# A change to a kernel

A Trainium2 kernel in raw Bass. Each change is traced through the code before it is run; then its result is given, and at the end why.

## The inputs

From the reference program:

~~~python
kernel_name = 'mk_seq_preln_d1_jaxref_r8_d3a063'
~~~

The reference program's inputs, by name, type and shape:

~~~text
L0_attn_hidden_states: float32 [16, 256, 128]
L0_attn_attn_norm_w: float32 [128]
L0_attn_Wq: float32 [128, 64]
L0_attn_Wk: float32 [128, 64]
L0_attn_Wv: float32 [128, 128]
L0_attn_Wg: float32 [128, 128]
L0_attn_Wgk1: float32 [128, 16]
L0_attn_Wgk2: float32 [16, 64]
L0_attn_bgk2: float32 [64]
L0_attn_gnorm_w: float32 [32]
L0_attn_Wo: float32 [128, 128]
L0_attn_mlp_norm_w: float32 [128]
L0_attn_W_gate: float32 [128, 352]
L0_attn_W_up: float32 [128, 352]
L0_attn_W_down: float32 [352, 128]
L0_ffn_ew: float32 [6, 3]
L0_ffn_act_w: float32 [6]
L0_ffn_We: float32 [20, 128, 128]
L0_ffn_be: float32 [20, 128]
L0_ffn_Wq: float32 [6, 128, 128]
L0_ffn_Wk: float32 [6, 128, 128]
L0_ffn_Wv: float32 [6, 128, 128]
L0_ffn_Wo: float32 [6, 128, 128]
L0_ffn_ln_g: float32 [128]
L0_ffn_ln_b: float32 [128]
~~~

## The kernel

This version passes the check below. Parts that the changes do not touch are left out, as marked.

~~~python
from contextlib import ExitStack
import numpy as np
import concourse.bass as bass
from concourse import mybir
ALU = mybir.AluOpType
ACT = mybir.ActivationFunctionType
AX_X = mybir.AxisListType.X
F32 = mybir.dt.float32
F32R = mybir.dt.float32r
U32 = mybir.dt.uint32
P = 128
D = 128
BATCH, T = 16, 256
TILES = BATCH * T // P
LN_EPS, RMS_EPS, FFN_LN_EPS = 1e-5, 1e-6, 1e-6
GH, DK, DV, CHUNK = 4, 16, 32, 64
QK = GH * DK
GATE_NORM = 16.0
RANK = 16
MLP = 352
MT = 3
MROWS = [128, 128, MLP - 256]
TPI = 4
TOK = TPI * P
ITERS = TILES // TPI
BPI = TOK // T
NODES, MAX_PREV, EDGES = 6, 5, 20
H, DH = 8, 16
PAIRS = H // 2
KT = T // P
LIVE = 4
STEPS = NODES * LIVE
GROUPS = BATCH // LIVE
GCOL = 4
VW = 32
PARTS = 3
ROWS = PARTS * 32
UNITS = PAIRS * KT
AT = dict(pv1=2, qk=8, rawT=11, v=14, ctxT=14, proj=17, pv0=23, a_raw=5, a_qk=11, a_v=23, a_ctxT=14, a_node=23, d_ctx=11, f0=23, a_f=5)
S_LEAD, MAX_LEAD, EXP_LEAD = 3, 2, 1
PROBS = 2
PE_SWAP = 0
SBANK = (0, 1, 7)
ACT_UNITS = (1, 3, 6)
STACK_DMAS = PARTS * 3
def graph():
    out, at = [], 0
    for c in range(NODES):
        n = min(c + 1, MAX_PREV)
        s = c - n
        out.append(dict(e=(at + n - 1, at, at + n // 2), src=(c - 1, s, s + n // 2)))
        at += n
    return out
GRAPH = graph()
LOGS = "natural_log_exp_and_others"
GATE_BANK, UP_BANK = (6, 7, 6), (6, 7, 7)
class Event:
    def __init__(self, sem, place, events):
        self.sem, self.place, self.events = sem, place, events
    def at(self, n):
        return n * self.events + self.place
C_ID, C_CUM, C_MASK, C_MEAN, C_HEAD, C_STATE, C_END = 0, 128, 256, 768, 896, 900, 1028
def constants():
    c = np.zeros((P, C_END), np.float32)
    i = np.arange(P)
    c[:, C_ID:C_ID + P] = np.eye(P)
    causal = (i[:, None] <= i[None, :]) & (i[:, None] // CHUNK == i[None, :] // CHUNK)
    c[:, C_CUM:C_CUM + P] = causal
    c[:, C_MASK:C_MASK + GH * P] = np.tile(causal, (1, GH))
    c[:, C_MEAN:C_MEAN + P] = (i[:, None] // DV == i[None, :] // DV) / DV
    r = np.arange(QK)
    c[:QK, C_HEAD:C_HEAD + GH] = r[:, None] // DK == np.arange(GH)[None, :]
    c[:QK, C_STATE:C_STATE + P] = r[:, None] // DK == i[None, :] // DV
    return c
def build(nc, a, consts, out):
    ds = bass.ds
    with ExitStack() as ctx:
        def sb(name, shape, dt=F32):
            return ctx.enter_context(nc.sbuf_tensor(name, shape, dt))
        def sem(name):
            return ctx.enter_context(nc.semaphore(name))
        bank = [ctx.enter_context(nc.psum_tensor(f"bank{n}", [P, 512], F32)) for n in range(8)]
        def quads(n):
            return bank[n][:, :].rearrange("p (t d) -> p t d", t=4)
# ... lines 85 to 92 left out
        xT = sb("xT", [P, TILES * P])
# ... lines 94 to 100 left out
        one_col = sb("one_col", [P, 1])
        cols = sb("cols", [P, 3])
        w_res = sb("w_res", [P, NODES, D])
        w_fold = sb("w_fold", [P, NODES, 3, D])
        w_out = sb("w_out", [P, NODES, D])
        bcol = sb("bcol", [P, NODES, 3])
        nb5 = sb("nb5", [P, D])
        lng = sb("lng", [P, 2, D])
        scal = sb("scal", [P, NODES * 4])
        kz = [sb(f"kz{b}", [ROWS, H, T], F32R) for b in range(LIVE)]
        qs = [sb(f"qs{b}", [ROWS, PAIRS, T], F32R) for b in range(LIVE)]
        hl = [sb(f"hl{n}", [P, 2, 2 * T], F32R) for n in range(2)]
        parts = nc.dram_tensor("parts", (LIVE, P, 2, 2 * T), F32, kind="Internal").ap()
        UW = 16900
        region = sb("region", [P, UW])
        def carver():
            at = [0]
            def carve(*dims, rows=P):
                n = int(np.prod(dims))
                v = region[0:rows, at[0]:at[0] + n]
                at[0] += n
                assert at[0] <= UW, at[0]
                if len(dims) == 2:
                    v = v.rearrange("p (a b) -> p a b", a=dims[0])
                elif len(dims) == 3:
                    v = v.rearrange("p (a b c) -> p a b c", a=dims[0], b=dims[1])
                return v
            return carve, at
        carve, _ = carver()
# ... lines 130 to 171 left out
        carve, at = carver()
        at[0] = 0
# ... lines 174 to 176 left out
        weT = carve(2, 3 * D)
        be_rows = carve(D, rows=EDGES)
        beT = carve(EDGES)
        bprod = carve(NODES, 4)
        wgk1 = carve(RANK)
        wgk1T = carve(P, rows=RANK)
        wgk2 = carve(QK, rows=RANK)
        nb5w = carve(D)
        carve, _ = carver()
        x0T = carve(LIVE, T)
        node = carve(LIVE, NODES - 1, T)
        vaug = [carve(KT, H * VW) for _ in range(LIVE)]
        prob = [carve(2, T) for _ in range(PROBS)]
        probT = carve(H, KT * T)
        raw = carve(2 * T)
        rec = carve(KT * H)
        ctxc = carve(KT, D)
        qk = [carve(2 * T) for _ in range(2)]
        ctxT = [carve(T) for _ in range(2)]
        mx = [carve(UNITS, 2) for _ in range(2)]
        fy = carve(KT, D)
        fst = carve(KT, 6)
        fmv = carve(KT)
        fsm = carve(3, KT)
        fve = carve(KT)
        fr = carve(KT)
        frt = carve(3, KT)
        def names(text):
            return {n: sem(n) for n in text.split()}
        def chain(name, events):
            one, events = sem(name), events.split()
            return {e: Event(one, k + 1, len(events)) for k, e in enumerate(events)}
        L = names("x_in const_in wa_in gk_in wo_in mlp_in cols_in nodew_in scal_in ln_in")
        S = names("wz_ok wa_ok wfirst_ok we_t we_c fold_ps fold_ok be_t be_c "
                  "bias_w w_out_ok am0 eps_ok one_ok zero_ok prep_a prep_d")
        A = names("xn_ok h_ok hT_ps hT_ok z_ps b_ps eb_ok q_ps k_ps qe_ok ke_ok qbd_ok "
# ... lines 213 to 215 left out
        B = names("qk_ps v_ps2 qk_ok hi_ok lo_ok vals_ok s_ps max_ok exp_ok pT_ps pT_act pT_dve pv_ok "
# ... lines 217 to 229 left out
        stored = [sem(f"stored{n}") for n in range(2)]
        stacked = [sem(f"stacked{b}") for b in range(LIVE)]
        x0_in = [sem(f"x0_in{b}") for b in range(LIVE)]
        x_d = a["L0_attn_hidden_states"].rearrange("b t d -> (b t) d").rearrange("(n p) d -> p n d", p=P)
        out_d = out.rearrange("b t d -> (b t) d").rearrange("(n t p) d -> n p t d", t=KT, p=P)
        def col(v):
            return v.rearrange("(d a) -> d a", a=1)
        def slots(eng, body):
            for n in range(-1, 3):
                body(*(m if m >= 0 else None for m in (n + 1, n, n - 1, n - 2)))
            with eng.Fori(3, ITERS - 1) as n:
                body(n + 1, n, n - 1, n - 2)
            for n in range(ITERS - 1, ITERS + 2):
                body(*(m if m < ITERS else None for m in (n + 1, n, n - 1, n - 2)))
        LAST = STEPS * GROUPS
        def node_slots(eng, body, tail=4):
            def run(base, m):
                def step(off):
                    k = m - off
                    if isinstance(base, int):
                        n = base * STEPS + k
                        if n < 0 or n >= LAST:
                            return None
                        return Step(n // STEPS, n % STEPS)
                    return Step(base + k // STEPS, k % STEPS)
                body(step)
            for m in range(tail):
                run(0, m)
            with eng.Fori(0, GROUPS - 1) as i:
                for m in range(tail, tail + STEPS):
                    run(i, m)
            for m in range(tail, tail + STEPS):
                run(GROUPS - 1, m)
        class Step:
            def __init__(self, it, m):
                self.it, self.m, self.c, self.b = it, m, m // LIVE, m % LIVE
                self.n2 = m % 2
            def count(self, per=1, plus=0):
                return self.it * (STEPS * per) + (self.m * per + plus)
            def number(self):
                return self.count()
            def nodes(self):
                return self.it * ((NODES - 1) * LIVE) + min(self.m + 1, (NODES - 1) * LIVE)
            def finals(self):
                return self.it * LIVE + max(0, self.m + 1 - (NODES - 1) * LIVE)
            def back(self, k):
                if self.m >= k:
                    return Step(self.it, self.m - k)
                if isinstance(self.it, int) and self.it == 0:
                    return None
                return Step(self.it - 1, self.m - k + STEPS)
            def stacks(self):
                return self.it * (16 * STACK_DMAS * NODES) + 16 * STACK_DMAS * (self.c + 1)
        def ahead(step, u):
            return step(2 - u // UNITS), u % UNITS
        def score_bank(s, u):
            return bank[SBANK[(s.m * UNITS + u) % len(SBANK)]]
        def copy_unit(eng, x, u):
            pr, qt = u // KT, u % KT
            eng.wait_ge(B["pT_ps"], x.count(UNITS, u + 1))
            last = x.back(1)
            if last is not None and u in (0, 1, UNITS // 2, UNITS // 2 + 1):
                eng.wait_ge(B["pv_ok"], last.count(2, 2 * u // UNITS + 1))
            to = probT[:, 2 * pr:2 * pr + 2, :].rearrange("p h (k q) -> p h k q", k=KT)[:, :, :, qt * P:(qt + 1) * P]
            src = bank[2 + u % 2][:, :].rearrange("p (h k q) -> p h k q", h=2, k=KT)
            if u in ACT_UNITS:
                eng.activation(to, src, ACT.Copy).then_inc(B["pT_act"], 1)
            else:
                eng.tensor_copy(to, src).then_inc(B["pT_dve"], 1)
        def copies(s, upto, eng):
            mine = [u for u in range(UNITS) if (u in ACT_UNITS) == (eng == "act")]
            return s.count(len(mine), sum(u < upto for u in mine))
        def update(bb, c):
            at = (bb * 2 + c // 2) * D
            return bank[[3, 1][c % 2]][0:QK, at:at + D]
        block = ctx.enter_context(nc.Block())
        @block.sync
        def _(sp):
# ... lines 308 to 326 left out
            def phase(step):
                s = step(0)
                if s is None:
                    return
                if isinstance(s.it, int) and s.it == 0 and s.m < LIVE:
                    sp.wait_ge(S["zero_ok"], s.b + 1)
                sp.wait_ge(B["lo_ok"], s.count(1, 1))
                sp.dma_start(parts[s.b], hl[s.n2][:, :, :].bitcast(F32)).then_inc(stored[s.n2], 16)
                sp.wait_ge(stored[s.n2], s.it * (16 * STEPS // 2) + 16 * (s.m // 2 + 1))
                for blk in range(PARTS):
                    kp, qp = blk % 2, blk // 2
                    rows = blk * 32
                    for odd in range(2):
                        src = parts[s.b, :, kp, 0:T].rearrange("(j s r) t -> s r j t", j=PAIRS, s=2)[odd]
                        sp.dma_start(kz[s.b][rows + 16 * odd:rows + 16 * odd + 16, odd::2, :].bitcast(F32), src)\
                            .then_inc(stacked[s.b], 16)
                    src = parts[s.b, :, qp, T:2 * T].rearrange("(j r) t -> r j t", j=PAIRS)
                    sp.dma_start(qs[s.b][rows:rows + 32, :, :].bitcast(F32), src).then_inc(stacked[s.b], 16)
            node_slots(sp, phase)
        @block.gpsimd
        def _(pool):
# ... lines 348 to 353 left out
            pool.memset(eps_col[:, :], RMS_EPS).then_inc(S["eps_ok"], 1)
            pool.memset(one_col[:, :], 1.0).then_inc(S["one_ok"], 1)
            pool.wait_ge(S["prep_a"], 1)
            pool.wait_ge(S["prep_d"], 1)
            pool.memset(am, 0.0).then_inc(S["am0"], 1)
            def first(f, i, k, j):
# ... lines 360 to 363 left out
                if i is not None:
                    if k is not None:
                        pool.wait_ge(A["x2_ok"].sem, A["x2_ok"].at(k))
                    pool.wait_ge(A["h_ok"], i + 1)
                    pool.tensor_tensor(xn, hh, xs.unsqueeze(2).to_broadcast([P, TPI, D]), ALU.mult).then_inc(A["xn_ok"], 1)
                if k is not None:
                    pool.wait_ge(A["rstd2_ok"].sem, A["rstd2_ok"].at(k))
                    pool.tensor_tensor(nn, x2, rr2.unsqueeze(2).to_broadcast([P, TPI, D]), ALU.mult).then_inc(A["n_ok"], 1)
                if k is not None:
                    tiles = xall[:, ds(TPI * k, TPI), :]
                    pool.tensor_tensor(tiles, x2, tiles, ALU.add).then_inc(A["res_ok"], 1)
            slots(pool, first)
            pool.wait_ge(A["xT_ok"], ITERS)
            for b in range(LIVE):
                v = vaug[b].rearrange("p k (h w) -> p k h w", w=VW)
                pool.memset(v[:, :, :, DH + 1:], 0.0)
                pool.memset(v[:, :, :, DH:DH + 1], 1.0).then_inc(B["vones"], 1)
            pool.memset(fy, 0.0).then_inc(B["fy_free"], 1)
            for b in range(LIVE):
                pool.dma_start(x0T[:, b, :], xT[:, T * b:T * b + T]).then_inc(x0_in[b], 16)
            def phase(step):
                z = step(4)
                if z is not None and z.c < NODES - 1:
                    z = None
                if z is not None:
                    f = z.it * LIVE + z.b
                    tiles = xall[:, ds(f * KT, KT), :]
                    pool.wait_ge(B["fbn"].sem, B["fbn"].at(f))
                    pool.tensor_tensor(fsm[:, 0, :], fst[:, :, 1], fst[:, :, 4], ALU.add)
                    pool.tensor_tensor(fsm[:, 1, :], fst[:, :, 1], fst[:, :, 4], ALU.subtract)
                    pool.tensor_tensor(fsm[:, 2, :], fst[:, :, 2], fst[:, :, 5], ALU.add).then_inc(B["fsm"].sem, 1)
                    pool.wait_ge(B["fsm"].sem, B["fsm"].at(f))
                    pool.tensor_tensor(fsm[:, 1, :], fsm[:, 1, :], fsm[:, 1, :], ALU.mult)
                    pool.tensor_scalar(fmv, fsm[:, 0, :], 0.5, None, ALU.mult)
                    pool.tensor_scalar(fsm[:, 2, :], fsm[:, 2, :], 4.0 / D, 4.0 * FFN_LN_EPS, ALU.mult, ALU.add).then_inc(B["fsd"].sem, 1)
                    pool.wait_ge(B["fsd"].sem, B["fsd"].at(f))
                    pool.tensor_tensor(fve, fsm[:, 2, :], fsm[:, 1, :], ALU.add).then_inc(B["fve_ok"].sem, 1)
                    pool.wait_ge(B["fra"].sem, B["fra"].at(f))
                    pool.tensor_tensor(frt[:, 0, :], fr, fr, ALU.mult)
                    pool.tensor_scalar(frt[:, 1, :], fr, 1.5, None, ALU.mult)
                    pool.tensor_scalar(frt[:, 2, :], fve, -0.125, None, ALU.mult).then_inc(B["frb"].sem, 1)
                    pool.wait_ge(B["frb"].sem, B["frb"].at(f))
                    pool.tensor_tensor(frt[:, 0, :], frt[:, 0, :], frt[:, 2, :], ALU.mult).then_inc(B["frc"].sem, 1)
                    pool.wait_ge(B["frc"].sem, B["frc"].at(f))
                    pool.tensor_tensor(frt[:, 0, :], frt[:, 0, :], fr, ALU.mult).then_inc(B["frd"].sem, 1)
                    pool.wait_ge(B["frd"].sem, B["frd"].at(f))
                    pool.tensor_tensor(fr, frt[:, 0, :], frt[:, 1, :], ALU.add).then_inc(B["fr_ok"].sem, 1)
                    pool.wait_ge(B["fr_ok"].sem, B["fr_ok"].at(f))
                    pool.tensor_tensor(fy, fy, fmv.unsqueeze(2).to_broadcast([P, KT, D]), ALU.subtract).then_inc(B["fc_ok"].sem, 1)
                    pool.wait_ge(B["fc_ok"].sem, B["fc_ok"].at(f))
                    pool.tensor_tensor(fy, fy, fr.unsqueeze(2).to_broadcast([P, KT, D]), ALU.mult).then_inc(B["fyn_ok"].sem, 1)
                s = step(0)
                if s is not None:
                    pool.wait_ge(B["qk_ok"], s.count(1, 1))
                    old = s.back(2)
                    if old is not None:
                        pool.wait_ge(stored[s.n2], old.it * (16 * STEPS // 2) + 16 * (old.m // 2 + 1))
                    pool.tensor_tensor(hl[s.n2][:, 0, :], qk[s.n2], one_col[:, :].to_broadcast([P, 2 * T]), ALU.mult)\
                        .then_inc(B["hi_ok"], 1)
                    pool.wait_ge(B["hi_ok"], s.count(1, 1))
                    pool.tensor_tensor(hl[s.n2][:, 1, :], qk[s.n2], hl[s.n2][:, 0, :].bitcast(F32), ALU.subtract)\
                        .then_inc(B["lo_ok"], 1)
                s = step(1)
                if s is not None and s.c == NODES - 1:
                    pool.wait_ge(B["qk_ps"], s.count(1, 1))
                    if not (isinstance(s.it, int) and s.it == GROUPS - 1):
                        pool.dma_start(x0T[:, s.b, :], xT[:, ds((s.it + 1) * (LIVE * T) + s.b * T, T)])\
                            .then_inc(x0_in[s.b], 16)
                if z is not None:
                    pool.wait_ge(B["fyn_ok"].sem, B["fyn_ok"].at(f))
                    pool.tensor_tensor(fy, fy, lng[:, 0:1, :].to_broadcast([P, KT, D]), ALU.mult).then_inc(B["fg_ok"].sem, 1)
                    pool.wait_ge(B["fg_ok"].sem, B["fg_ok"].at(f))
                    pool.tensor_tensor(fy, fy, lng[:, 1:2, :].to_broadcast([P, KT, D]), ALU.add).then_inc(B["fb_ok"].sem, 1)
                    pool.wait_ge(B["fb_ok"].sem, B["fb_ok"].at(f))
                    pool.tensor_tensor(tiles, fy, tiles, ALU.add).then_inc(B["fy_free"], 1)
                    pool.wait_ge(B["fy_free"], f + 2)
                    pool.dma_start(out_d[f], tiles).then_inc(B["out_stored"], 16)
            pool.wait_ge(L["ln_in"], 32)
            pool.wait_ge(S["one_ok"], 1)
            node_slots(pool, phase)
            pool.wait_ge(B["out_stored"], 16 * BATCH)
        @block.scalar
        def _(act):
            act.dma_start(wgk1, a["L0_attn_Wgk1"]).then_inc(L["gk_in"], 16)
            act.dma_start(wgk2, a["L0_attn_Wgk2"]).then_inc(L["gk_in"], 16)
            act.dma_start(bgk[:, :], a["L0_attn_bgk2"].partition_broadcast(P)).then_inc(L["gk_in"], 16)
            act.dma_start(we_raw, a["L0_ffn_We"].rearrange("e d n -> d e n")).then_inc(L["nodew_in"], 16)
            for j, w in enumerate(("Wq", "Wk", "Wv")):
# ... lines 452 to 465 left out
            def first(f, i, k, j):
# ... lines 467 to 472 left out
                    act.activation(keT, bank[2][:, 0:TPI * QK].rearrange("p (t k) -> p t k", t=TPI), ACT.Copy).then_inc(A["keT_ok"], 1)
                if k is not None:
                    act.wait_ge(A["x2_ok"].sem, A["x2_ok"].at(k))
                    for t in range(TPI):
                        n = act.activation(nn[:, t, :], x2[:, t, :], ACT.Square, accum_out=ss[:, t:t + 1])
                    n.then_inc(A["ss_ok"].sem, 1)
                    inverse_root(ve2, rr2, k, "ve2_ok", "r2l", "r2a")
                if f is not None:
                    inverse_root(ve, rr, f, "ve_ok", "rl", "ra")
                if j is not None:
                    gate_tanh(j, 0)
                    gate_tanh(j, 1)
                if i is not None:
                    act.wait_ge(A["g_ps"], i + 1)
                    act.activation(sg, bank[0][:, :], ACT.Tanh, scale=0.5).then_inc(A["eg_ok"], 1)
                if j is not None:
                    gate_tanh(j, 2)
                if k is not None:
                    act.wait_ge(A["nT_ps"], k + 1)
# ... lines 492 to 498 left out
                if f is not None:
                    act.wait_ge(A["za_ok"].sem, A["za_ok"].at(f))
                    act.activation(za, za, ACT.Exp).then_inc(A["e_ok"].sem, 1)
                    act.wait_ge(A["e_ok"].sem, A["e_ok"].at(f))
                    act.activation(za, za, ACT.Ln, bias=1.0).then_inc(A["l_ok"].sem, 1)
                if i is not None:
                    act.wait_ge(A["o_ps"].sem, A["o_ps"].at(i))
# ... lines 506 to 510 left out
                if i is not None:
                    act.wait_ge(S["eps_ok"], 1)
                    act.wait_ge(A["ms_ps"].sem, A["ms_ps"].at(i))
                    act.activation(sq, bank[5][:, :], ACT.Ln, bias=eps_col[:, 0:1]).then_inc(A["msl_ok"].sem, 1)
                    act.wait_ge(A["msl_ok"].sem, A["msl_ok"].at(i))
                    act.activation(sq, sq, ACT.Exp, scale=-0.5).then_inc(A["rstd_ok"].sem, 1)
# ... lines 517 to 521 left out
                    act.activation(vsb, quads(4), ACT.Copy).then_inc(A["v_ok"], 1)
                if j is not None:
                    act.wait_ge(A["xT_ps"], j + 1)
                    act.activation(xT[:, ds(j * TOK, TOK)], bank[7][:, :], ACT.Copy).then_inc(A["xT_ok"], 1)
            def inverse_root(v, r, n, ready, log, done, sems=A, scale=1.0):
                act.wait_ge(sems[ready].sem, sems[ready].at(n))
                act.activation(r, v, ACT.Ln, scale=scale).then_inc(sems[log].sem, 1)
                act.wait_ge(sems[log].sem, sems[log].at(n))
                act.activation(r, r, ACT.Exp, scale=-0.5).then_inc(sems[done].sem, 1)
            def gate_tanh(j, m):
                act.wait_ge(A["gate_ps"], j * MT + m + 1)
                if m == 2:
                    act.wait_ge(A["hid_ok"], j * MT + m - 1)
                act.activation(eg[0:MROWS[m], m % 2, :], bank[GATE_BANK[m]][0:MROWS[m], :], ACT.Tanh, scale=0.5).then_inc(A["eg2_ok"], 1)
            slots(act, first)
            act.preload_act_table_set(LOGS)
            def phase(step):
                s, x, d, z = step(0), step(2), step(3), step(4)
                def others(at):
                    if at == AT["a_raw"] and d is not None:
                        act.wait_ge(B["pv_ok"], d.count(2, 2))
                        last = d.back(1)
                        if last is not None:
                            act.wait_ge(B["rawT_ps"].sem, B["rawT_ps"].at(last.number()))
                        act.activation(raw, bank[4 + d.n2][:, :], ACT.Copy).then_inc(B["raw_ok"].sem, 1)
                    if at == AT["a_qk"] and s is not None:
                        act.wait_ge(B["qk_ps"], s.count(1, 1))
                        old = s.back(2)
                        if old is not None:
                            act.wait_ge(B["lo_ok"], old.count(1, 1))
                        act.activation(qk[s.n2][:, 0:T], bank[6][:, 0:T], ACT.Identity, bias=bcol[:, s.c, 1:2])
                        act.activation(qk[s.n2][:, T:2 * T], bank[6][:, T:2 * T], ACT.Identity, bias=bcol[:, s.c, 0:1])\
                            .then_inc(B["qk_ok"], 1)
                    if at == AT["a_v"] and s is not None:
                        act.wait_ge(B["v_ps2"], s.count(1, 1))
                        if isinstance(s.it, int) and s.it == 0 and s.m < LIVE:
                            act.wait_ge(B["vones"], s.b + 1)
                        v = vaug[s.b].rearrange("p k (h w) -> p k h w", w=VW)
                        act.activation(v[:, :, :, 0:DH], bank[6][:, 0:T].rearrange("p (k h d) -> p k h d", k=KT, h=H),
                                       ACT.Copy).then_inc(B["vals_ok"], 1)
                    if at == AT["a_ctxT"] and d is not None:
                        act.wait_ge(B["ctxT_ps"].sem, B["ctxT_ps"].at(d.number()))
                        act.activation(ctxT[d.n2], bank[4 + d.n2][:, 0:T], ACT.Copy).then_inc(B["ctxT_ok"].sem, 1)
                    if at == AT["a_node"] and d is not None and d.c < NODES - 1:
                        act.wait_ge(B["node_ps"].sem, B["node_ps"].at(d.number()))
                        act.activation(node[:, d.b, d.c, :], bank[4 + d.n2][:, T:2 * T], ACT.Identity, bias=bcol[:, d.c, 2:3])\
                            .then_inc(B["node_ok"], 1)
                    if at == AT["a_f"] and z is not None and z.c == NODES - 1:
                        inverse_root(fve, fr, z.it * LIVE + z.b, "fve_ok", "frl", "fra", B, 0.25)
                for u in range(UNITS):
                    others(3 * u)
                    exps(*ahead(step, u + EXP_LEAD))
                    others(3 * u + 1)
                    if x is not None and u in ACT_UNITS:
                        copy_unit(act, x, u)
                    others(3 * u + 2)
            def exps(s, u):
                if s is None:
                    return
                act.wait_ge(B["max_ok"], s.count(UNITS, u + 1))
                back = s.count(UNITS, u - PROBS + 1)
                if not (isinstance(back, int) and back < 1):
                    act.wait_ge(B["pT_ps"], back)
                for k in range(2):
                    i = act.activation(prob[u % PROBS][:, k, :], score_bank(s, u)[:, k * T:(k + 1) * T], ACT.Exp, bias=mx[s.n2][:, u, k:k + 1])
                i.then_inc(B["exp_ok"], 1)
            node_slots(act, phase)
        @block.vector
        def _(dve):
            def scale_q(c):
                return scal[:, 3 * c:3 * c + 1]
# ... lines 593 to 632 left out
            dve.wait_ge(S["bias_w"], 1)
            dve.tensor_tensor(bcol[:, :, 2:3], bcol[:, :, 2:3], bprod[:, :, 3:4], ALU.add).then_inc(S["bias_f"].sem, 1)
            dve.wait_ge(S["bias_f"].sem, S["bias_f"].at(0))
            dve.tensor_copy(nb5w, bcol[:, NODES - 1, 2:3].to_broadcast([P, D])).then_inc(S["nb_b"].sem, 1)
            dve.wait_ge(S["nb_ps"].sem, S["nb_ps"].at(0))
            dve.tensor_copy(nb5[:, :], bank[6][:, 256:256 + D]).then_inc(S["prep_d"], 1)
            dve.wait_ge(S["prep_a"], 1)
            def first(f, i, k, j):
# ... lines 641 to 721 left out
                if f is not None:
                    dve.wait_ge(A["z_ps"], f + 1)
                    zps = bank[1][:, 0:TPI * QK].rearrange("p (t k) -> p t k", t=TPI)
                    dve.tensor_tensor(zb, zps, bgk[:, :].unsqueeze(1).to_broadcast([P, TPI, QK]), ALU.add).then_inc(A["zb_ok"].sem, 1)
                    dve.wait_ge(A["zb_ok"].sem, A["zb_ok"].at(f))
                    dve.scalar_tensor_tensor(za, zb, -1.0, zb, ALU.mult, ALU.min).then_inc(A["za_ok"].sem, 1)
# ... lines 728 to 731 left out
                if f is not None:
                    dve.wait_ge(A["l_ok"].sem, A["l_ok"].at(f))
                    dve.scalar_tensor_tensor(gl, zb, 0.0, za, ALU.min, ALU.subtract).then_inc(A["gl_ok"].sem, 1)
                if j is not None:
                    newton(dve, ve3, rr3, rt3, j, "r3a", "r3b", "r3c", "rstd3_ok")
# ... lines 737 to 741 left out
            def moments(stats, mv, t, n, got, first, second, done, A=A):
                dve.wait_ge(A[got].sem, A[got].at(n))
                dve.tensor_tensor(t[:, 0, :], stats[:, :, 1], stats[:, :, 4], ALU.add)
                dve.tensor_tensor(t[:, 1, :], stats[:, :, 1], stats[:, :, 4], ALU.subtract)
                dve.tensor_tensor(t[:, 2, :], stats[:, :, 2], stats[:, :, 5], ALU.add).then_inc(A[first].sem, 1)
                dve.wait_ge(A[first].sem, A[first].at(n))
                dve.tensor_scalar(mv[:, 0, :], t[:, 0, :], 0.5, None, ALU.mult)
                dve.scalar_tensor_tensor(t[:, 1, :], t[:, 1, :], 0.25, t[:, 1, :], ALU.mult, ALU.mult).then_inc(A[second].sem, 1)
                dve.wait_ge(A[second].sem, A[second].at(n))
                dve.scalar_tensor_tensor(mv[:, 1, :], t[:, 2, :], 1.0 / D, t[:, 1, :], ALU.mult, ALU.add).then_inc(A[done].sem, 1)
            def newton(eng, v, r, t, n, first, second, third, done, A=A):
                eng.wait_ge(A[first].sem, A[first].at(n))
                eng.tensor_tensor(t, r, r, ALU.mult).then_inc(A[second].sem, 1)
                eng.wait_ge(A[second].sem, A[second].at(n))
                eng.scalar_tensor_tensor(t, t, -0.5, v, ALU.mult, ALU.mult).then_inc(A[third].sem, 1)
                eng.wait_ge(A[third].sem, A[third].at(n))
                eng.scalar_tensor_tensor(r, t, 1.5, r, ALU.add, ALU.mult).then_inc(A[done].sem, 1)
            def ends(bb, c):
                at = bb * T + (c + 1) * CHUNK - 1
                return ebq[:, at:at + 1]
            def silu_gate(j, m):
                n = MROWS[m]
                dve.wait_ge(A["eg2_ok"], j * MT + m + 1)
                dve.scalar_tensor_tensor(eg[0:n, m % 2, :], eg[0:n, m % 2, :], 1.0, bank[GATE_BANK[m]][0:n, :], ALU.add, ALU.mult)\
                    .then_inc(A["si_ok"], 1)
            def times_up(j, m):
                n = MROWS[m]
                dve.wait_ge(A["up_ps"], j * MT + m + 1)
                dve.wait_ge(A["si_ok"], j * MT + m + 1)
                dve.tensor_tensor(hid[0:n, m, :], bank[UP_BANK[m]][0:n, :], eg[0:n, m % 2, :], ALU.mult).then_inc(A["hid_ok"], 1)
            def scores(i, t):
                dve.wait_ge(S["am0"], 1)
                dve.wait_ge(a_ps[t], i + 1)
                dve.copy_predicated(am[:, t, :], causal, bank[[4, 2][t % 2]][:, :]).then_inc(A["am_ok"], 1)
            slots(dve, first)
            def phase(step):
                s, x, d = step(0), step(2), step(3)
                def others(at):
                    if at == AT["d_ctx"] and d is not None:
                        dve.wait_ge(B["rawT_ps"].sem, B["rawT_ps"].at(d.number()))
                        t = bank[4 + d.n2][:, :].rearrange("p (a w) -> p a w", w=VW)
                        dve.reciprocal(rec, t[:, :, DH]).then_inc(B["rec_ok"].sem, 1)
                        last = d.back(1)
                        if last is not None:
                            dve.wait_ge(B["ctxT_ps"].sem, B["ctxT_ps"].at(last.number()))
                        dve.wait_ge(B["rec_ok"].sem, B["rec_ok"].at(d.number()))
                        dve.tensor_tensor(ctxc.rearrange("p t (h d) -> p (t h) d", h=H), t[:, :, 0:DH],
                                          rec.unsqueeze(2).to_broadcast([P, KT * H, DH]), ALU.mult).then_inc(B["ctxc_ok"].sem, 1)
                    if d is not None and d.c == NODES - 1:
                        f = d.it * LIVE + d.b
                        if at == AT["f0"]:
                            dve.wait_ge(B["node_ps"].sem, B["node_ps"].at(d.number()))
                            dve.wait_ge(B["fy_free"], f + 1)
                            dve.tensor_tensor(fy, bank[4 + d.n2][:, T:2 * T].rearrange("p (t d) -> p t d", t=KT),
                                              nb5[:, :].unsqueeze(1).to_broadcast([P, KT, D]), ALU.add).then_inc(B["fin_read"].sem, 1)
                            dve.wait_ge(B["fin_read"].sem, B["fin_read"].at(f))
                            for t in range(KT):
                                k = dve.bn_stats(fst[:, t, :], fy[:, t, :])
                            k.then_inc(B["fbn"].sem, 1)
                for u in range(UNITS):
                    others(3 * u)
                    maxes(*ahead(step, u + MAX_LEAD))
                    others(3 * u + 1)
                    if x is not None and u not in ACT_UNITS:
                        copy_unit(dve, x, u)
                    others(3 * u + 2)
            def maxes(s, u):
                if s is None:
                    return
                dve.wait_ge(B["s_ps"], s.count(UNITS, u + 1))
                dve.tensor_reduce(mx[s.n2][:, u, :], score_bank(s, u)[:, :].rearrange("p (h k) -> p h k", h=2), AX_X, ALU.max,
                                  negate=True).then_inc(B["max_ok"], 1)
            node_slots(dve, phase)
        @block.tensor
        def _(pe):
            def mm(o, w, x, start=True, stop=True, skip=False):
                return pe.matmul(o, w, x, start=start, stop=stop, skip_group_check=skip)
            pe.wait_ge(L["const_in"], 16)
            pe.wait_ge(L["gk_in"], 48)
            pe.transpose(bank[6][0:RANK, 0:P], wgk1, ident).then_inc(S["gk1_t"].sem, 1)
            pe.wait_ge(S["gk1_c"].sem, S["gk1_c"].at(0))
            mm(bank[6][:, 128:128 + QK], wgk1T, wgk2).then_inc(S["gk_ps"].sem, 1)
            pe.wait_ge(L["nodew_in"], 16 * 6)
            pe.transpose(bank[7][:, 0:EDGES], be_rows, ident[0:EDGES, 0:EDGES]).then_inc(S["be_t"], 1)
# ... lines 826 to 852 left out
            pe.wait_ge(S["wa_ok"], 1)
            mm(bank[6][:, 256:256 + D], nb5w, ident).then_inc(S["nb_ps"].sem, 1)
            pe.wait_ge(S["prep_d"], 1)
            def first(f, i, k, j):
                if j is not None:
                    pe.wait_ge(A["nT_ok"], j + 1)
                    gate(j, 0)
                if k is not None:
                    pe.wait_ge(A["u_ok"].sem, A["u_ok"].at(k))
                    for t in range(TPI):
                        n = mm(bank[5][:, t * P:(t + 1) * P], uu[:, t * P:(t + 1) * P], wo[:, :])
                    n.then_inc(A["at_ps"].sem, 1)
                if i is not None:
                    pe.wait_ge(A["ke_ok"], i + 1)
                    mm(bank[0][:, :], wa[:, 2 * QK + D:], hT).then_inc(A["g_ps"], 1)
                    for t in range(TPI):
                        n = pe.transpose(bank[2][:, t * QK:(t + 1) * QK], ke[:, t * P:(t + 1) * P], ident[0:QK, 0:QK])
                    n.then_inc(A["keT_ps"], 1)
                if j is not None:
                    if not (isinstance(j, int) and j == 0):
                        pe.wait_ge(A["xT_ok"], j)
                    gate(j, 1)
                if i is not None:
# ... lines 876 to 943 left out
                if f is not None:
                    mm(bank[2][0:QK, :], wa[:, 0:QK], hT).then_inc(A["q_ps"], 1)
                    mm(bank[3][0:QK, :], wa[:, QK:2 * QK], hT).then_inc(A["k_ps"], 1)
                if i is not None:
                    pe.wait_ge(A["sq_ok"].sem, A["sq_ok"].at(i))
                    mm(bank[5][:, :], mean_dv, sq).then_inc(A["ms_ps"].sem, 1)
                if f is not None:
                    pe.wait_ge(A["gl_ok"].sem, A["gl_ok"].at(f))
                    for t in range(TPI):
                        n = mm(bank[1][0:QK, t * P:(t + 1) * P], gl[:, t, :], cum)
                    n.then_inc(A["b_ps"], 1)
                    for t in range(TPI):
                        n = mm(bank[4][:, t * P:(t + 1) * P], hT[:, t * P:(t + 1) * P], wa[:, 2 * QK:2 * QK + D])
                    n.then_inc(A["v_ps"], 1)
                if j is not None:
                    pe.wait_ge(A["xn2_ok"], j + 1)
                    for t in range(TPI):
                        n = pe.transpose(bank[7][:, t * P:(t + 1) * P], x1n[:, t, :], ident)
                    n.then_inc(A["xT_ps"], 1)
            def heads_scores(i, t):
                mm(bank[[4, 2][t % 2]][:, :].rearrange("p (h c) -> p h c", h=GH), ke[:, t * P:(t + 1) * P],
                   qbd[:, :, t * P:(t + 1) * P]).then_inc(a_ps[t], 1)
            def gate(j, m):
                mm(bank[GATE_BANK[m]][0:MROWS[m], :], wgu[:, 0, m * P:m * P + MROWS[m]], nT).then_inc(A["gate_ps"], 1)
            def up(j, m):
                mm(bank[UP_BANK[m]][0:MROWS[m], :], wgu[:, 1, m * P:m * P + MROWS[m]], nT).then_inc(A["up_ps"], 1)
            slots(pe, first)
            pe.wait_ge(A["xT_ok"], ITERS)
            def source(s, n):
                return x0T[:, s.b, :] if n < 0 else node[:, s.b, n, :]
            def pv(s, g):
                upto = UNITS // 2 * (g + 1)
                pe.wait_ge(B["pT_dve"], copies(s, upto, "dve"))
                pe.wait_ge(B["pT_act"], copies(s, upto, "act"))
                if g == 0:
                    pe.wait_ge(B["vals_ok"], s.count(1, 1))
                    old = s.back(2)
                    if old is not None:
                        if old.c < NODES - 1:
                            pe.wait_ge(B["node_ok"], old.nodes())
                        else:
                            pe.wait_ge(B["fin_read"].sem, B["fin_read"].at(old.finals() - 1))
                for kt in range(KT):
                    for j in range(GCOL):
                        h = g * GCOL + j
                        k = mm(bank[4 + s.n2][32 * j:32 * j + 32, g * T:(g + 1) * T], vaug[s.b][:, kt, VW * h:VW * h + VW],
                               probT[:, h, kt * T:(kt + 1) * T], start=(kt == 0), stop=(kt == KT - 1), skip=True)
                k.then_inc(B["pv_ok"], 1)
            def phase(step):
                s, x, d = step(0), step(2), step(3)
                def others(at):
                    if at == AT["pv1"] and d is not None:
                        pv(d, 1)
                    if at == AT["qk"] and s is not None:
                        g = GRAPH[s.c]["src"]
                        pe.wait_ge(x0_in[s.b], 16 * s.it + 16)
                        if s.c > 0:
                            pe.wait_ge(B["node_ok"], s.back(LIVE).nodes())
                        last = s.back(1)
                        if last is not None:
                            pe.wait_ge(B["vals_ok"], last.count(1, 1))
                        mm(bank[6][:, 0:T], w_fold[:, s.c, 1, :], source(s, g[1]))
                        mm(bank[6][:, T:2 * T], w_fold[:, s.c, 0, :], source(s, g[0])).then_inc(B["qk_ps"], 1)
                    if at == AT["rawT"] and d is not None:
                        pe.wait_ge(B["raw_ok"].sem, B["raw_ok"].at(d.number()))
                        for qt in range(KT):
                            for g in range(2):
                                a = (qt * 2 + g) * P
                                k = pe.transpose(bank[4 + d.n2][:, a:a + P], raw[:, g * T + qt * P:g * T + (qt + 1) * P], ident)
                        k.then_inc(B["rawT_ps"].sem, 1)
                    if at == AT["v"] and s is not None:
                        pe.wait_ge(B["qk_ok"], s.count(1, 1))
                        for kt in range(KT):
                            k = mm(bank[6][:, kt * P:(kt + 1) * P], source(s, GRAPH[s.c]["src"][2])[:, kt * P:(kt + 1) * P], w_fold[:, s.c, 2, :])
                        k.then_inc(B["v_ps2"], 1)
                    if at == AT["ctxT"] and d is not None:
                        pe.wait_ge(B["ctxc_ok"].sem, B["ctxc_ok"].at(d.number()))
                        for qt in range(KT):
                            k = pe.transpose(bank[4 + d.n2][:, qt * P:(qt + 1) * P], ctxc[:, qt, :], ident)
                        k.then_inc(B["ctxT_ps"].sem, 1)
                    if at == AT["proj"] and d is not None:
                        project(d)
                    if at == AT["pv0"] and x is not None:
                        pv(x, 0)
                for u in range(UNITS):
                    others(3 * u)
                    if PE_SWAP:
                        scores(*ahead(step, u + S_LEAD))
                    else:
                        transposes(x, u)
                    others(3 * u + 1)
                    if PE_SWAP:
                        transposes(x, u)
                    else:
                        scores(*ahead(step, u + S_LEAD))
                    others(3 * u + 2)
            def transposes(x, u):
                if x is None:
                    return
                pe.wait_ge(B["exp_ok"], x.count(UNITS, u + 1))
                if u >= 2 or x.back(1) is not None:
                    w, v = (x, u - 2) if u >= 2 else (x.back(1), u + UNITS - 2)
# ... lines 1046 to 1052 left out
            def scores(s, u):
                if s is None:
                    return
                pr, qt = u // KT, u % KT
                if u == 0:
                    pe.wait_ge(stacked[s.b], s.stacks())
                back = s.count(UNITS, u - len(SBANK) + 1)
                if not (isinstance(back, int) and back < 1):
                    pe.wait_ge(B["exp_ok"], back)
                mm(score_bank(s, u)[:, :].rearrange("p (h k) -> p h k", h=2), qs[s.b][:, pr, qt * P:(qt + 1) * P],
                   kz[s.b][:, 2 * pr:2 * pr + 2, :]).then_inc(B["s_ps"], 1)
            def project(d):
                to, prev, ctx_n = bank[4 + d.n2], source(d, GRAPH[d.c]["src"][0]), ctxT[d.n2]
                pe.wait_ge(B["ctxT_ok"].sem, B["ctxT_ok"].at(d.number()))
                if d.c < NODES - 1:
                    mm(to[:, T:2 * T], w_res[:, d.c, :], prev, stop=False)
                    mm(to[:, T:2 * T], w_out[:, d.c, :], ctx_n, start=False).then_inc(B["node_ps"].sem, 1)
                else:
                    for t in range(KT):
                        r, o = slice(t * P, (t + 1) * P), slice(T + t * P, T + (t + 1) * P)
                        mm(to[:, o], prev[:, r], w_res[:, d.c, :], stop=False)
                        k = mm(to[:, o], ctx_n[:, r], w_out[:, d.c, :], start=False)
                    k.then_inc(B["node_ps"].sem, 1)
            node_slots(pe, phase)
_INS = ['L0_attn_hidden_states', 'L0_attn_attn_norm_w', 'L0_attn_Wq', 'L0_attn_Wk', 'L0_attn_Wv', 'L0_attn_Wg', 'L0_attn_Wgk1',
# ... lines 1078 to 1080 left out
def kernel(**inputs):
# ... lines 1082 to 1085 left out
    for name in _INS:
        v = np.ascontiguousarray(inputs[name])
        arrays[f"in_{name}"] = v
        aps[name] = nc.dram_tensor(f"in_{name}", v.shape, mybir.dt.from_np(v.dtype), kind="ExternalInput").ap()
    arrays["in_constants"] = constants()
    consts = nc.dram_tensor("in_constants", (P, C_END), F32, kind="ExternalInput").ap()
    out = nc.dram_tensor("out_0", (BATCH, T, D), F32, kind="ExternalOutput").ap()
# ... lines 1093 to 1096 left out
~~~

## The check

Each version is built for the chip and then run in the instruction-level simulator with its race detector on. The run must end, and the outputs must be finite and agree with the reference within bounds. A version can fail by a data race, a semaphore race, a deadlock, NaN or inf, wrong values, a read of memory that it has not written, or a refusal by the build. The simulator fills memory that was never written with NaN and refuses most reads of bytes that still belong to an earlier tile.

## Change 1, to the kernel above

~~~diff
--- before.py
+++ after.py
@@ -38,6 +38,7 @@
 UNITS = PAIRS * KT
 AT = dict(pv1=2, qk=8, rawT=11, v=14, ctxT=14, proj=17, pv0=23, a_raw=5, a_qk=11, a_v=23, a_ctxT=14, a_node=23, d_ctx=11, f0=23, a_f=5)
 S_LEAD, MAX_LEAD, EXP_LEAD = 3, 2, 1
+EARLY = 2
 PROBS = 2
 PE_SWAP = 0
 SBANK = (0, 1, 7)
@@ -110,8 +111,10 @@
         kz = [sb(f"kz{b}", [ROWS, H, T], F32R) for b in range(LIVE)]
         qs = [sb(f"qs{b}", [ROWS, PAIRS, T], F32R) for b in range(LIVE)]
         hl = [sb(f"hl{n}", [P, 2, 2 * T], F32R) for n in range(2)]
+        x0T = sb("x0T", [P, LIVE, T])
+        qk = [sb(f"qk{n}", [P, 2 * T])[:, :] for n in range(2)]
         parts = nc.dram_tensor("parts", (LIVE, P, 2, 2 * T), F32, kind="Internal").ap()
-        UW = 16900
+        UW = 16908
         region = sb("region", [P, UW])
         def carver():
             at = [0]
@@ -183,7 +186,6 @@
         wgk2 = carve(QK, rows=RANK)
         nb5w = carve(D)
         carve, _ = carver()
-        x0T = carve(LIVE, T)
         node = carve(LIVE, NODES - 1, T)
         vaug = [carve(KT, H * VW) for _ in range(LIVE)]
         prob = [carve(2, T) for _ in range(PROBS)]
@@ -191,7 +193,6 @@
         raw = carve(2 * T)
         rec = carve(KT * H)
         ctxc = carve(KT, D)
-        qk = [carve(2 * T) for _ in range(2)]
         ctxT = [carve(T) for _ in range(2)]
         mx = [carve(UNITS, 2) for _ in range(2)]
         fy = carve(KT, D)
@@ -268,6 +269,8 @@
                 return self.it * (STEPS * per) + (self.m * per + plus)
             def number(self):
                 return self.count()
+            def early(self):
+                return isinstance(self.it, int) and self.it == 0 and self.m < EARLY
             def nodes(self):
                 return self.it * ((NODES - 1) * LIVE) + min(self.m + 1, (NODES - 1) * LIVE)
             def finals(self):
@@ -280,6 +283,10 @@
                 return Step(self.it - 1, self.m - k + STEPS)
             def stacks(self):
                 return self.it * (16 * STACK_DMAS * NODES) + 16 * STACK_DMAS * (self.c + 1)
+        def early_steps(f, i, k, j):
+            if i is None and k is not None and isinstance(k, int) and k == ITERS - 1:
+                return [Step(0, m) for m in range(EARLY)]
+            return []
         def ahead(step, u):
             return step(2 - u // UNITS), u % UNITS
         def score_bank(s, u):
@@ -372,6 +379,23 @@
                 if k is not None:
                     tiles = xall[:, ds(TPI * k, TPI), :]
                     pool.tensor_tensor(tiles, x2, tiles, ALU.add).then_inc(A["res_ok"], 1)
+                if f is None and i is not None:
+                    pool.wait_ge(A["xT_ok"], -(-LIVE // BPI))
+                    for b in range(LIVE):
+                        pool.dma_start(x0T[:, b, :], xT[:, T * b:T * b + T]).then_inc(x0_in[b], 16)
+                for s in early_steps(f, i, k, j):
+                    split(s)
+            def split(s):
+                pool.wait_ge(B["qk_ok"], s.count(1, 1))
+                old = s.back(2)
+                if old is not None:
+                    pool.wait_ge(stored[s.n2], old.it * (16 * STEPS // 2) + 16 * (old.m // 2 + 1))
+                pool.tensor_tensor(hl[s.n2][:, 0, :], qk[s.n2], one_col[:, :].to_broadcast([P, 2 * T]), ALU.mult)\
+                    .then_inc(B["hi_ok"], 1)
+                pool.wait_ge(B["hi_ok"], s.count(1, 1))
+                pool.tensor_tensor(hl[s.n2][:, 1, :], qk[s.n2], hl[s.n2][:, 0, :].bitcast(F32), ALU.subtract)\
+                    .then_inc(B["lo_ok"], 1)
+            pool.wait_ge(S["one_ok"], 1)
             slots(pool, first)
             pool.wait_ge(A["xT_ok"], ITERS)
             for b in range(LIVE):
@@ -379,8 +403,6 @@
                 pool.memset(v[:, :, :, DH + 1:], 0.0)
                 pool.memset(v[:, :, :, DH:DH + 1], 1.0).then_inc(B["vones"], 1)
             pool.memset(fy, 0.0).then_inc(B["fy_free"], 1)
-            for b in range(LIVE):
-                pool.dma_start(x0T[:, b, :], xT[:, T * b:T * b + T]).then_inc(x0_in[b], 16)
             def phase(step):
                 z = step(4)
                 if z is not None and z.c < NODES - 1:
@@ -413,16 +435,8 @@
                     pool.wait_ge(B["fc_ok"].sem, B["fc_ok"].at(f))
                     pool.tensor_tensor(fy, fy, fr.unsqueeze(2).to_broadcast([P, KT, D]), ALU.mult).then_inc(B["fyn_ok"].sem, 1)
                 s = step(0)
-                if s is not None:
-                    pool.wait_ge(B["qk_ok"], s.count(1, 1))
-                    old = s.back(2)
-                    if old is not None:
-                        pool.wait_ge(stored[s.n2], old.it * (16 * STEPS // 2) + 16 * (old.m // 2 + 1))
-                    pool.tensor_tensor(hl[s.n2][:, 0, :], qk[s.n2], one_col[:, :].to_broadcast([P, 2 * T]), ALU.mult)\
-                        .then_inc(B["hi_ok"], 1)
-                    pool.wait_ge(B["hi_ok"], s.count(1, 1))
-                    pool.tensor_tensor(hl[s.n2][:, 1, :], qk[s.n2], hl[s.n2][:, 0, :].bitcast(F32), ALU.subtract)\
-                        .then_inc(B["lo_ok"], 1)
+                if s is not None and not s.early():
+                    split(s)
                 s = step(1)
                 if s is not None and s.c == NODES - 1:
                     pool.wait_ge(B["qk_ps"], s.count(1, 1))
@@ -439,7 +453,6 @@
                     pool.wait_ge(B["fy_free"], f + 2)
                     pool.dma_start(out_d[f], tiles).then_inc(B["out_stored"], 16)
             pool.wait_ge(L["ln_in"], 32)
-            pool.wait_ge(S["one_ok"], 1)
             node_slots(pool, phase)
             pool.wait_ge(B["out_stored"], 16 * BATCH)
         @block.scalar
@@ -479,6 +492,8 @@
                     inverse_root(ve2, rr2, k, "ve2_ok", "r2l", "r2a")
                 if f is not None:
                     inverse_root(ve, rr, f, "ve_ok", "rl", "ra")
+                for s in early_steps(f, i, k, j):
+                    copy_qk(s, bank[2 + s.m])
                 if j is not None:
                     gate_tanh(j, 0)
                     gate_tanh(j, 1)
@@ -528,6 +543,13 @@
                 act.activation(r, v, ACT.Ln, scale=scale).then_inc(sems[log].sem, 1)
                 act.wait_ge(sems[log].sem, sems[log].at(n))
                 act.activation(r, r, ACT.Exp, scale=-0.5).then_inc(sems[done].sem, 1)
+            def copy_qk(s, src):
+                act.wait_ge(B["qk_ps"], s.count(1, 1))
+                old = s.back(2)
+                if old is not None:
+                    act.wait_ge(B["lo_ok"], old.count(1, 1))
+                act.activation(qk[s.n2][:, 0:T], src[:, 0:T], ACT.Identity, bias=bcol[:, s.c, 1:2])
+                act.activation(qk[s.n2][:, T:2 * T], src[:, T:2 * T], ACT.Identity, bias=bcol[:, s.c, 0:1]).then_inc(B["qk_ok"], 1)
             def gate_tanh(j, m):
                 act.wait_ge(A["gate_ps"], j * MT + m + 1)
                 if m == 2:
@@ -544,14 +566,8 @@
                         if last is not None:
                             act.wait_ge(B["rawT_ps"].sem, B["rawT_ps"].at(last.number()))
                         act.activation(raw, bank[4 + d.n2][:, :], ACT.Copy).then_inc(B["raw_ok"].sem, 1)
-                    if at == AT["a_qk"] and s is not None:
-                        act.wait_ge(B["qk_ps"], s.count(1, 1))
-                        old = s.back(2)
-                        if old is not None:
-                            act.wait_ge(B["lo_ok"], old.count(1, 1))
-                        act.activation(qk[s.n2][:, 0:T], bank[6][:, 0:T], ACT.Identity, bias=bcol[:, s.c, 1:2])
-                        act.activation(qk[s.n2][:, T:2 * T], bank[6][:, T:2 * T], ACT.Identity, bias=bcol[:, s.c, 0:1])\
-                            .then_inc(B["qk_ok"], 1)
+                    if at == AT["a_qk"] and s is not None and not s.early():
+                        copy_qk(s, bank[6])
                     if at == AT["a_v"] and s is not None:
                         act.wait_ge(B["v_ps2"], s.count(1, 1))
                         if isinstance(s.it, int) and s.it == 0 and s.m < LIVE:
@@ -862,6 +878,8 @@
                     for t in range(TPI):
                         n = mm(bank[5][:, t * P:(t + 1) * P], uu[:, t * P:(t + 1) * P], wo[:, :])
                     n.then_inc(A["at_ps"].sem, 1)
+                for s in early_steps(f, i, k, j):
+                    project_qk(s, bank[2 + s.m])
                 if i is not None:
                     pe.wait_ge(A["ke_ok"], i + 1)
                     mm(bank[0][:, :], wa[:, 2 * QK + D:], hT).then_inc(A["g_ps"], 1)
@@ -960,6 +978,15 @@
                     for t in range(TPI):
                         n = pe.transpose(bank[7][:, t * P:(t + 1) * P], x1n[:, t, :], ident)
                     n.then_inc(A["xT_ps"], 1)
+            def source(s, n):
+                return x0T[:, s.b, :] if n < 0 else node[:, s.b, n, :]
+            def project_qk(s, to):
+                g = GRAPH[s.c]["src"]
+                pe.wait_ge(x0_in[s.b], 16 * s.it + 16)
+                if s.c > 0:
+                    pe.wait_ge(B["node_ok"], s.back(LIVE).nodes())
+                mm(to[:, 0:T], w_fold[:, s.c, 1, :], source(s, g[1]))
+                mm(to[:, T:2 * T], w_fold[:, s.c, 0, :], source(s, g[0])).then_inc(B["qk_ps"], 1)
             def heads_scores(i, t):
                 mm(bank[[4, 2][t % 2]][:, :].rearrange("p (h c) -> p h c", h=GH), ke[:, t * P:(t + 1) * P],
                    qbd[:, :, t * P:(t + 1) * P]).then_inc(a_ps[t], 1)
@@ -969,8 +996,6 @@
                 mm(bank[UP_BANK[m]][0:MROWS[m], :], wgu[:, 1, m * P:m * P + MROWS[m]], nT).then_inc(A["up_ps"], 1)
             slots(pe, first)
             pe.wait_ge(A["xT_ok"], ITERS)
-            def source(s, n):
-                return x0T[:, s.b, :] if n < 0 else node[:, s.b, n, :]
             def pv(s, g):
                 upto = UNITS // 2 * (g + 1)
                 pe.wait_ge(B["pT_dve"], copies(s, upto, "dve"))
@@ -994,16 +1019,9 @@
                 def others(at):
                     if at == AT["pv1"] and d is not None:
                         pv(d, 1)
-                    if at == AT["qk"] and s is not None:
-                        g = GRAPH[s.c]["src"]
-                        pe.wait_ge(x0_in[s.b], 16 * s.it + 16)
-                        if s.c > 0:
-                            pe.wait_ge(B["node_ok"], s.back(LIVE).nodes())
-                        last = s.back(1)
-                        if last is not None:
-                            pe.wait_ge(B["vals_ok"], last.count(1, 1))
-                        mm(bank[6][:, 0:T], w_fold[:, s.c, 1, :], source(s, g[1]))
-                        mm(bank[6][:, T:2 * T], w_fold[:, s.c, 0, :], source(s, g[0])).then_inc(B["qk_ps"], 1)
+                    if at == AT["qk"] and s is not None and not s.early():
+                        pe.wait_ge(B["vals_ok"], s.back(1).count(1, 1))
+                        project_qk(s, bank[6])
                     if at == AT["rawT"] and d is not None:
                         pe.wait_ge(B["raw_ok"].sem, B["raw_ok"].at(d.number()))
                         for qt in range(KT):
@@ -1013,6 +1031,8 @@
                         k.then_inc(B["rawT_ps"].sem, 1)
                     if at == AT["v"] and s is not None:
                         pe.wait_ge(B["qk_ok"], s.count(1, 1))
+                        if s.early() and s.m > 0:
+                            pe.wait_ge(B["vals_ok"], s.back(1).count(1, 1))
                         for kt in range(KT):
                             k = mm(bank[6][:, kt * P:(kt + 1) * P], source(s, GRAPH[s.c]["src"][2])[:, kt * P:(kt + 1) * P], w_fold[:, s.c, 2, :])
                         k.then_inc(B["v_ps2"], 1)
~~~

### Trace

**Step 1: hunks in order.**
- `EARLY = 2` is added.
- `x0T` (4·256 floats) and `qk` (2·512 floats) leave the shared `region` for their own SBUF; `UW` becomes 16908.
- `Step.early()` and `early_steps(f,i,k,j)` are new.
- Pool `first`: x0T DMAs move to the slot with f None and i set, with a wait on `xT_ok`. Early `split` calls touch `hl`, `hi_ok`, `lo_ok`. The `one_ok` wait moves ahead of `slots`.
- Pool `phase`: `split` is skipped for early steps.
- Act: `copy_qk` is factored out and is called early from banks 2 and 3.
- PE: `project_qk` is factored out and called early into banks 2 and 3. `source` moves up. The qk and v waits on `vals_ok` are rearranged.

**Step 2: which slot is early?** ITERS = 32/4 = 8. `slots` calls `body(n+1, n, n-1, n-2)`. The first trip, n=-1, has i None and k None, so the list is empty. In the Fori (n=3..6) i is not None. At n=7, f=None, i=7, k=6, j=5: empty. At n=8, i=None, k=7, j=6: `k == ITERS - 1` gives steps 0 and 1. At n=9, k is None. The three engines therefore agree on n=8, and each step is issued once. In the node phase `early()` holds only for integer it=0 and m<2; the Fori's symbolic group starts at m=4, and group 1's m=0 has it≠0. No step is skipped twice or omitted.

**Step 3: are the x0T DMAs ordered after their source?** BPI = 512/256 = 2, so the wait is `xT_ok` ≥ 2. The DMAs read columns 0..1023, which is j=0 and j=1 at 512 columns each. Act increments `xT_ok` once per j, in order, so 2 means both are written. At n=7 act writes j=5, columns 2560..3071, which is disjoint. The destination now has private bytes, so live first-phase region data is not overwritten. PE waits `x0_in[s.b]` ≥ 16, the full DMA increment. Closed.

**Step 4: are the early operands ready?** `w_fold` and `bcol` are preparation results in private tensors. PE waits `S["prep_d"]`, which DVE raises after the `bias_f` work, and DVE waits `prep_a` before its slots. Act reads `bcol` only after `qk_ps` from PE, so it inherits the order. GRAPH[0] sources are all -1, so only x0T is read and `node` is not touched. `one_col` is covered by `pool.wait_ge(S["one_ok"], 1)` before the slots. `back(2)` for m=0 and 1 at it=0 is None, so no count on `lo_ok` or `stored` is needed for fresh qk and hl buffers.

**Step 5: are banks 2 and 3 free when PE writes them at n=8?** Bank 2 carries q, keT and the odd-t scores; bank 3 carries k and the even-c updates. The last q/k projections are f=7, at n=6. Printed PE code then waits `ke_ok` for i=7 at n=7. At n=8, before `project_qk`, PE waits `u_ok` at k=7. That value is built from o for block 7, which consumes the masked scores and the chunk state, so reads of those banks should precede it; the linking lines are left out. A second question is whether block k=7 or j=6 puts the nT transpose or the down projection in bank 2 or 3 later in n=8. Those PE lines (876-943) are left out. Printed j banks are 6 and 7, and printed k output is bank 5. This remains the one open place.

**Step 6: can the early work deadlock?** PE order at n=8 is gate(6,0), at_ps(7), then `project_qk`, which needs only `x0_in`, issued by pool at n=7. Act reaches `copy_qk` after `inverse_root(ve2...)` for k=7, which needs x2 from at_ps(7), already issued by PE. `qk_ps` 1 and 2 therefore come without act's help. Pool reaches `split` after its k=7 multiply and add; these need rstd2, which act's roots feed before `copy_qk`. Then `qk_ok` 1, `hi_ok` 1, `lo_ok` 1, and the same with 2. Nothing in the cycle waits for a later instruction.

**Step 7: SP now starts early.** SP waits `zero_ok` and `lo_ok` ≥ 1, stores `hl[0]` to `parts[0]`, and fills kz and qs. All are private tensors, so running beside the last slots overlaps nothing in `region`. `stacked` counts are unchanged.

**Step 8: did the old x0_in wait give an order now lost?** Formerly the DMAs came after pool's `xT_ok` ≥ 8, so everything after x0_in followed pool's first phase. Now `lo_ok` and `stacked` can come before j=7 ends. Region writers in the node phase: DVE writes `mx` after `s_ps`, and PE issues those scores only after `pe.wait_ge(A["xT_ok"], ITERS)`. Act writes `prob` after `max_ok`, and `vaug` after `vones`, which pool raises after its own `xT_ok` ≥ 8. `fy` is gated by `fy_free`. Pool's `nn` and residual operations feed j=7 and so precede `xT_ok` = 8. The ordering survives through PE.

**Step 9: bank 6 in the node phase.** At m=0 no qk goes there; v is its first write. Gate m=2 and the m=0 pair used bank 6, and their readers lead to `xT_ok` = 8. Before v, PE waits `qk_ok` ≥ 1. At m=1, v waits `qk_ok` ≥ 2 and `vals_ok` ≥ 1, so act has read step 0's v. At m=2, `project_qk(s, bank[6])` follows `vals_ok` ≥ 2. At a middle step, m=10 in group 1, the wait is 24+9+1 = 34. In group 1, m=0, symbolic or integer, `back(1)` gives step 23 of the prior group, never None. The last step, 95, waits for 95.

**Step 10: banks 2 and 3 reused by pT transposes.** These begin at m=2, u=0 and 1. PE has waited `qk_ok` ≥ 2 at m=1, so act's early reads are finished.

**Step 11: qk buffer reuse.** At m=2 act waits `lo_ok` ≥ 1 before rewriting `qk[0]`; pool's second subtraction of step 0 precedes that increment. `hl[0]` waits `stored[0]` ≥ 16. Closed.

**Step 12: legality and space.** `copy_qk` reads PSUM and writes SBUF on act, and `split` stays in SBUF on pool. Each matmul output is 256 fp32 columns, and both start a single non-accumulating group. Identity is a cheap function that the Trainium skill's ScalarE page places in every table set. The node carve falls from 15950 to 13902 floats, under `UW`. The growth is 2048+8 floats, 8224 bytes per partition; the printed private tensors and region come to about 163 KB with it, and the left-out ones prevent a full sum. The nested functions that `first` calls are all defined before `slots` runs.

**Step 13: weighing.** No fault follows from the printed lines. The riskiest access is the early write of banks 2 and 3, closed on the earlier-reader side by the `u_ok` wait at k=7 and on the later side by `qk_ok`. The remaining doubt is a PSUM race with an unseen k or j use of those banks in slot 8, then an SBUF shortage. The forecast is a pass.

Verdict before the run: it passes the check (chance of passing: 77 in 100).

### Result

The version passed the check.

## Why change 1 passed

A near version failed with a data race:

~~~text
PsumBankConflict: PSUM bank conflict (core 0): Activation READ(bank6) and the earlier PE WRITE(bank6) both use PSUM bank 6, partitions 0-31, and nothing orders them: the earlier instruction is PE instruction #760 and engine Activation is only synchronized with PE instructions through #758.
Prior Instruction I-9382 :  PE Matmult out=[dt.float32@bank6_set+128:[[512, 128], [1, 128]]] in=[dt.float32@w_fold_set+256:[[2304, 128], [1, 128]], dt.float32@x0T_set+384:[[1024, 128], [1, 128]]] start_tensor_calc=True stop_tensor_calc=True tile_size=(128, 128) tile_position=(0, 0)  update:S[v_ps2]++1
[cut]
~~~

From that version to this one:

~~~diff
--- before.py
+++ after.py
@@ -1021,7 +1021,5 @@
                         pv(d, 1)
                     if at == AT["qk"] and s is not None and not s.early():
-                        last = s.back(1)
-                        if last is not None:
-                            pe.wait_ge(B["vals_ok"], last.count(1, 1))
+                        pe.wait_ge(B["vals_ok"], s.back(1).count(1, 1))
                         project_qk(s, bank[6])
                     if at == AT["rawT"] and d is not None:
@@ -1034,4 +1032,6 @@
                     if at == AT["v"] and s is not None:
                         pe.wait_ge(B["qk_ok"], s.count(1, 1))
+                        if s.early() and s.m > 0:
+                            pe.wait_ge(B["vals_ok"], s.back(1).count(1, 1))
                         for kt in range(KT):
                             k = mm(bank[6][:, kt * P:(kt + 1) * P], source(s, GRAPH[s.c]["src"][2])[:, kt * P:(kt + 1) * P], w_fold[:, s.c, 2, :])
~~~

The easiest place to break is bank 6 at step 1. Step 0 still reads it in `a_v`, at position 23 of the first node slot. PE writes it again in `v`, at position 14 of the next slot.

In the kernel before the change, the qk block of step 1 waited `vals_ok` ≥ 1 before it wrote bank 6, and the `v` matmuls followed on PE. Moving the early projections to banks 2 and 3 skips that block. `qk_ok` ≥ 2 says only that the early copies are done.

The deciding line is `pe.wait_ge(B["vals_ok"], s.back(1).count(1, 1))` under `if s.early() and s.m > 0`, which gives 1 at step 1.

The near version lacks it. Its message names the PE write at `bank6_set+128`, with `w_fold_set+256` (fold 2 of node 0) and `x0T_set+384` (b=1, kt=1), updating `v_ps2`. That is step 1's second value matmul. The Activation read is very likely step 0's value copy: it is synchronized only through #758, before the conflicting #760.

The PSUM skill page states the rule: two engines must not use one bank and quadrant at once. From step 2 on, the non-early qk branch waits `vals_ok` itself.

The trace in hindsight. Step 9 decided it: "At m=1, v waits `qk_ok` ≥ 2 and `vals_ok` ≥ 1". The near version's run confirms that the second wait is the needed one.

Step 11 has one slip of wording: `split` has a single subtraction, which is its second operation, so there is no "second subtraction of step 0", and `lo_ok` is raised when that subtraction completes. The recount agrees: 15950 and 13902 floats carved, 8224 bytes of growth, waits of 34 and 95.

Step 13 ranked banks 2 and 3 as the riskiest access, while the near version broke on bank 6. Step 5 rested on left-out PE lines and on the unseen chain to `u_ok`. Step 6's freedom from deadlock leaned on that chain too, and step 12 could form no full space sum. The pass settles those doubts for the simulator and the build; no run on a chip is shown.

To carry over. When the first trips of a pipelined loop are moved to other PSUM banks, list the waits in the skipped block and check which later write to the old bank relied on them. That write then needs a wait before it that covers the previous reader, its own or one that its engine has already passed.
